# A change to a kernel

A Trainium2 kernel in Tile for eight cores. Each change is traced through the code before it is run; then its result is given, and at the end why.

## The inputs

From the reference program:

~~~python
kernel_name = 'mk_xattn_seq_d2_seqx_r4_da6764'
~~~

The reference program's inputs, by name, type and shape, before any split over the cores:

~~~text
x: bfloat16 [8, 512, 256]
ctx_768: bfloat16 [8, 64, 192]
L0_xattn_ln1_w: bfloat16 [256]
L0_xattn_ln1_b: bfloat16 [256]
L0_xattn_ln2_w: bfloat16 [192]
L0_xattn_ln2_b: bfloat16 [192]
L0_xattn_ln3_w: bfloat16 [256]
L0_xattn_ln3_b: bfloat16 [256]
L0_xattn_Wq: bfloat16 [256, 256]
L0_xattn_Wkv: bfloat16 [192, 512]
L0_xattn_Wproj: bfloat16 [256, 256]
L0_xattn_bproj: bfloat16 [256]
L0_xattn_W1: bfloat16 [256, 1024]
L0_xattn_b1: bfloat16 [1024]
L0_xattn_W2: bfloat16 [1024, 256]
L0_xattn_b2: bfloat16 [256]
L1_xattn_Wq1: bfloat16 [256, 1024]
L1_xattn_Wk1: bfloat16 [256, 1024]
L1_xattn_Wv1: bfloat16 [256, 1024]
L1_xattn_Wo1: bfloat16 [1024, 256]
L1_xattn_bo1: bfloat16 [256]
L1_xattn_Wq2: bfloat16 [256, 1024]
L1_xattn_Wk2: bfloat16 [192, 1024]
L1_xattn_Wv2: bfloat16 [192, 1024]
L1_xattn_Wo2: bfloat16 [1024, 256]
L1_xattn_bo2: bfloat16 [256]
L1_xattn_Wp: bfloat16 [256, 2048]
L1_xattn_bp: bfloat16 [2048]
L1_xattn_Wf: bfloat16 [1024, 256]
L1_xattn_bf: bfloat16 [256]
L1_xattn_g1: bfloat16 [256]
L1_xattn_b1: bfloat16 [256]
L1_xattn_g2: bfloat16 [256]
L1_xattn_b2: bfloat16 [256]
L1_xattn_g3: bfloat16 [256]
L1_xattn_b3: bfloat16 [256]
~~~

## The kernel

This version passes the check below.

~~~python
from contextlib import nullcontext
from types import SimpleNamespace
from concourse import mybir
from concourse.libnrt import (
    PhysicalAddress,
    get_dma_mask_from_physical,
    logical_to_physical_core_id,
)
from concourse.masks import make_identity
BF = mybir.dt.bfloat16
F32 = mybir.dt.float32
AF = mybir.ActivationFunctionType
ALU = mybir.AluOpType
AX = mybir.AxisListType
CORES = ("core_a", "core_b", "hbm")
GROUP = [list(range(8))]
EPS = 1e-5
T = 512
NC = 4
D = 256
def input_shard_spec():
    return {"x": (CORES, None, None), "ctx_768": (CORES, None, None)}
def run(gen):
    for _ in gen:
        pass
def steps(gen, n):
    for _ in range(n):
        if next(gen, "end") == "end":
            return False
    return True
def seq(*gens):
    for g in gens:
        yield from g
def par(*gens):
    gens = list(gens)
    while gens:
        for g in list(gens):
            if next(g, "end") == "end":
                gens.remove(g)
            else:
                yield
def weave(a, b, ratio=1.0):
    acc = 0.0
    for _ in a:
        acc += ratio
        n, acc = int(acc), acc - int(acc)
        steps(b, n)
        yield
    yield from b
def kernel(tc, ins, outs):
    nc = tc.nc
    out = outs[0]
    pe, act, dve, pool, sp = nc.tensor, nc.scalar, nc.vector, nc.gpsimd, nc.sync
    with (
        tc.sbuf_pool(name="const", bufs=1) as cp,
        tc.sbuf_pool(name="w", bufs=1) as wp,
        tc.sbuf_pool(name="work", bufs=1) as sb,
        tc.sbuf_pool(name="small", bufs=4) as sm,
        tc.psum_pool(name="psum", bufs=1) as pp,
        tc.manual_schedule(engines={mybir.EngineType.Pool, mybir.EngineType.SP}),
    ):
        def ps(kind, which, shape, dt=F32):
            tag = kind + str(which)
            return pp.tile(shape, dt, name=tag, tag=tag)
        mhalf = cp.tile([128, 4], F32, name="mhalf")
        dve.memset(mhalf[:], -0.5)
        warm = cp.tile([128, 1], F32, name="warm")
        act.activation(warm[:], mhalf[:, 0:1], AF.Exp)
        ident = cp.tile([128, 128], BF, name="ident")
        make_identity(nc, ident[:])
        mask = cp.tile([128, 8], BF, name="mask")
        dve.memset(mask[:], 1.0)
        pool.affine_select(out=mask[:], in_=mask[:], pattern=[[-16, 8]], compare_op=ALU.is_ge, fill=0.0, base=0, channel_multiplier=1)
        pool.affine_select(out=mask[:], in_=mask[:], pattern=[[16, 8]], compare_op=ALU.is_ge, fill=0.0, base=15, channel_multiplier=-1)
        ones = cp.tile([128, 1], BF, name="ones")
        dve.memset(ones[:], 1.0)
        x_in = sb.tile([128, NC, D], BF, name="x_in")
        xv = ins["x"][0, :, :].rearrange("(c p) d -> p c d", p=128)
        ctx = sb.tile([64, 192], BF, name="ctx")
        v2rows = cp.tile([4, 96], BF, name="v2rows")
        vec_groups = (
            (("L0_xattn_ln1_w", 2), ("L0_xattn_ln1_b", 2)),
            (("L0_xattn_ln3_w", 2), ("L0_xattn_ln3_b", 2), ("L0_xattn_b1", 8), ("L1_xattn_g1", 2), ("L1_xattn_b1", 2)),
            (("L1_xattn_g2", 2), ("L1_xattn_b2", 2), ("L1_xattn_g3", 2), ("L1_xattn_b3", 2), ("L1_xattn_bp", 16)),
        )
        vrows, vtile, vcol = [], [], {}
        for gi, group in enumerate(vec_groups):
            n = sum(k for _, k in group)
            vrows.append(cp.tile([n if gi < 2 else 128, 128], BF, name="vrows%d" % gi))
            vtile.append(cp.tile([128, n], F32, name="vecs%d" % gi))
            r = 0
            for name, k in group:
                vcol[name] = (gi, r, k)
                r += k
        pool.memset(vrows[2][:], 0.0)
        def load_vec(name):
            gi, r, k = vcol[name]
            sp.dma_start(out=vrows[gi][r:r + k, :], in_=ins[name][:].rearrange("(r p) -> r p", p=128))
        def load_vecs(gi):
            for name, _ in vec_groups[gi]:
                load_vec(name)
        def load_w(name, p):
            src = ins[name]
            k, m = src.shape
            t = wp.tile([p, k // p, m], BF, name="w_" + name)
            sp.dma_start(out=t[:], in_=src[:, :].rearrange("(k p) m -> p k m", p=p))
            return t
        bias_bc = {}
        def load_bc(name):
            t = cp.tile([128, D], BF, name="bb_" + name)
            sp.dma_start(out=t[:], in_=ins[name][None, :].to_broadcast([128, D]))
            bias_bc[name] = t
        sp.dma_start(out=x_in[:, 0:2], in_=xv[:, 0:2])
        sp.dma_start(out=ctx[:], in_=ins["ctx_768"][0, :, :])
        load_vecs(0)
        sp.dma_start(out=x_in[:, 2:4], in_=xv[:, 2:4])
        sp.dma_start(out=v2rows[0:2, :], in_=ins["L0_xattn_ln2_w"][:].rearrange("(r p) -> r p", p=96))
        sp.dma_start(out=v2rows[2:4, :], in_=ins["L0_xattn_ln2_b"][:].rearrange("(r p) -> r p", p=96))
        Wkv = load_w("L0_xattn_Wkv", 96)
        Wq = load_w("L0_xattn_Wq", 128)
        Wk2 = load_w("L1_xattn_Wk2", 96)
        Wq2 = load_w("L1_xattn_Wq2", 128)
        Wproj = load_w("L0_xattn_Wproj", 128)
        load_bc("L0_xattn_bproj")
        W1 = load_w("L0_xattn_W1", 128)
        load_vecs(1)
        load_bc("L0_xattn_b2")
        W2 = load_w("L0_xattn_W2", 128)
        load_bc("L1_xattn_bo1")
        Wk1 = load_w("L1_xattn_Wk1", 128)
        Wq1 = load_w("L1_xattn_Wq1", 128)
        Wv1 = load_w("L1_xattn_Wv1", 128)
        load_vecs(2)
        Wv2 = load_w("L1_xattn_Wv2", 96)
        Wo1 = load_w("L1_xattn_Wo1", 128)
        load_bc("L1_xattn_bo2")
        Wo2 = load_w("L1_xattn_Wo2", 128)
        load_bc("L1_xattn_bf")
        Wp = load_w("L1_xattn_Wp", 128)
        Wf = load_w("L1_xattn_Wf", 128)
        vbd0 = cp.tile([128, 8, 34], BF, name="vbd0")
        dve.memset(vbd0[:], 0.0)
        dve.memset(vbd0[0:64, :, 16:17], 1.0)
        dve.memset(vbd0[64:128, :, 33:34], 1.0)
        vbd2 = cp.tile([128, 8, 130], BF, name="vbd2")
        dve.memset(vbd2[:], 0.0)
        dve.memset(vbd2[0:64, :, 64:65], 1.0)
        dve.memset(vbd2[64:128, :, 129:130], 1.0)
        kbd2 = sb.tile([128, 8, 128], BF, name="kbd2")
        dve.memset(kbd2[:], 0.0)
        last = {}
        def heat(kind, w, n):
            t = ps(kind, w, [128, 512])
            for _ in range(n):
                pe.matmul(t[:], lhsT=ident[:], rhs=vbd2[:, 0:4, 0:128], start=True, stop=True)
        def build_vecs(gi, which):
            n = vtile[gi].shape[1]
            t = ps("m", which, [128, n], BF)
            pe.transpose(t[:], vrows[gi][0:n, :], ident[0:n, 0:n])
            dve.tensor_copy(vtile[gi][:], t[:])
        def col(name, i):
            gi, r, _ = vcol[name]
            return vtile[gi][:, r + i:r + i + 1]
        def rows_stats(src, n, npart):
            st = sm.tile([npart, n, 6], F32, name="st", tag="st%d" % npart)
            mv = sm.tile([npart, n, 2], F32, name="mv", tag="mv%d" % npart)
            rs = sm.tile([npart, n], F32, name="rs", tag="rs%d" % npart)
            for c in range(n):
                dve.bn_stats(st[:, c], src(c))
                dve.bn_aggr(mv[:, c], st[:, c])
            dve.tensor_scalar(out=rs[:], in0=mv[:, :, 1], scalar1=EPS, scalar2=None, op0=ALU.add)
            pool.tensor_tensor(out=rs[:], in0=rs[:], in1=mhalf[0:npart, 0:n], op=ALU.pow)
            return mv, rs
        def rows_apply(dst, src, n, mv, rs):
            for c in range(n):
                last["xn"] = dve.tensor_scalar(out=dst(c), in0=src(c), scalar1=mv[:, c, 0:1], scalar2=rs[:, c:c + 1], op0=ALU.subtract, op1=ALU.mult)
        def rows_norm(dst, src, n, npart):
            rows_apply(dst, src, n, *rows_stats(src, n, npart))
        class Group:
            def __init__(self, c0, n, w):
                self.c0, self.n, self.w, self.W = c0, n, w, n * 128
                self.chunks = range(c0, c0 + n)
                self.toks = slice(c0 * 128, (c0 + n) * 128)
        def layernorm_T(x, xT, h, gname, bname, after=None):
            urgent = h is GB and gname == "L1_xattn_g1"
            xn = sm.tile([128, h.n, D], BF, name="xn", tag="xn", bufs=3)
            with tc.high_priority(offset=400) if urgent else nullcontext():
                mv, rs = rows_stats(lambda c: x[:, h.c0 + c], h.n, 128)
            if after is not None:
                after()
            if "on" in last and gname in ("L1_xattn_g2", "L1_xattn_g3"):
                yield
                with tc.issue_after(last["on"].ins):
                    rows_apply(lambda c: xn[:, c], lambda c: x[:, h.c0 + c], h.n, mv, rs)
            else:
                with tc.high_priority(offset=400) if urgent else nullcontext():
                    rows_apply(lambda c: xn[:, c], lambda c: x[:, h.c0 + c], h.n, mv, rs)
            yield
            tp = ps("m", h.w, [128, 2, h.W], BF)
            with tc.high_priority(offset=400) if urgent else nullcontext():
                for c in range(h.n):
                    for k in range(2):
                        pe.transpose(tp[:, k, c * 128:(c + 1) * 128], xn[:, c, k * 128:(k + 1) * 128], ident[:])
                for k in range(2):
                    last["aff"] = dve.tensor_scalar(out=xT[:, k, h.toks], in0=tp[:, k], scalar1=col(gname, k), scalar2=col(bname, k), op0=ALU.mult, op1=ALU.add)
            yield
        def residual(res, x, h, bias):
            for c in h.chunks:
                pool.tensor_tensor(out=res[:, c], in0=x[:, c], in1=bias_bc[bias][:], op=ALU.add)
        def out_proj(xo, lhsT, W, nk, res, h):
            for c in h.chunks:
                y = ps("om"[(c - h.c0) % 2], h.w, [128, D])
                for k in range(nk):
                    pe.matmul(y[:], lhsT=lhsT[:, k, c * 128:(c + 1) * 128], rhs=W[:, k, :], start=k == 0, stop=k == nk - 1)
                dve.tensor_tensor(out=xo[:, c], in0=y[:], in1=res[:, c], op=ALU.add)
                yield
        def token_tile(name, tag, bufs):
            return sb.tile([128, NC, D], F32, name=name, tag=tag, bufs=bufs)
        def feat_tile(name, n, tag, bufs):
            return sb.tile([128, n, T], BF, name=name, tag=tag, bufs=bufs)
        yT = sb.tile([96, 2, 2, 64], BF, name="yT")
        cT = sb.tile([96, 2, 2, 64], BF, name="cT")
        kbd0 = sb.tile([128, 2, 8, 64], BF, name="kbd0")
        vecs2 = cp.tile([96, 4], F32, name="vecs2")
        def ctx_branch():
            v2ps = ps("o", 1, [96, 4], BF)
            pe.transpose(v2ps[:], v2rows[:], ident[0:4, 0:4])
            dve.tensor_copy(vecs2[:], v2ps[:])
            yn = sb.tile([64, 192], BF, name="yn")
            rows_norm(lambda c: yn[:], lambda c: ctx[:], 1, 64)
            cps = ps("m", 1, [96, 2, 2, 64], BF)
            for k in range(2):
                pe.transpose(cps[:, 0, k], yn[:, k * 96:(k + 1) * 96], ident[0:64, 0:64])
                pe.transpose(cps[:, 1, k], ctx[:, k * 96:(k + 1) * 96], ident[0:64, 0:64])
            yield
            for k in range(2):
                act.activation(yT[:, k], cps[:, 0, k][:, None, :].to_broadcast([96, 2, 64]), AF.Identity, bias=vecs2[:, 2 + k:3 + k], scale=vecs2[:, k:k + 1])
            for r in range(2):
                act.copy(cT[:, :, r], cps[:, 1])
            yield
            kps = ps("s", 1, [128, 2, 64])
            for m in range(2):
                for k in range(2):
                    pe.matmul(kps[:, m], lhsT=Wkv[:, k, m * 128:(m + 1) * 128], rhs=yT[:, k, 0], start=k == 0, stop=k == 1)
            for m in range(2):
                dve.tensor_tensor(
                    out=kbd0[:, m],
                    in0=kps[:, m][:, None, :].to_broadcast([128, 8, 64]),
                    in1=mask[:][:, :, None].to_broadcast([128, 8, 64]),
                    op=ALU.mult,
                )
            yield
            vp0 = ps("o", 1, [128, 8, 2, 16])
            for k in range(2):
                pe.matmul(vp0[:].rearrange("p a b c -> p (a b c)"), lhsT=yT[:, k].rearrange("p a b -> p (a b)"), rhs=Wkv[:, k, 256:512], start=k == 0, stop=k == 1)
            act.copy(vbd0[0:64, :, 0:16], vp0[0:64, :, 0])
            act.copy(vbd0[64:128, :, 17:33], vp0[64:128, :, 1])
            yield
        Mx = cp.tile([128, 2, 8, 128], BF, name="Mx")
        WqT = sb.tile([128, 8, D], BF, name="WqT", tag="P", bufs=3)
        def fold_keys(w):
            kp2 = ps("s", w, [128, 8, 64])
            for m in range(8):
                for k in range(2):
                    pe.matmul(kp2[:, m], lhsT=Wk2[:, k, m * 128:(m + 1) * 128], rhs=cT[:, k, 0], start=k == 0, stop=k == 1)
            act.copy(kbd2[0:64, :, 0:64], kp2[0:64])
            act.copy(kbd2[64:128, :, 64:128], kp2[64:128])
        def fold_wq(w, m):
            wt = ps("s", w, [128, 4, D], BF)
            for u in range(4):
                for k in range(2):
                    pe.transpose(wt[:, u, k * 128:(k + 1) * 128], Wq2[:, k, (m + u) * 128:(m + u + 1) * 128], ident[:])
            act.copy(WqT[:, m:m + 4], wt[:])
        def fold_mx(w, m):
            mp = ps("s", w, [128, 2, 4, 128])
            for k in range(2):
                for u in range(4):
                    pe.matmul(mp[:, k, u], lhsT=WqT[:, m + u, k * 128:(k + 1) * 128], rhs=kbd2[:, m + u], start=True, stop=True)
            act.copy(Mx[:, 0, m:m + 4], mp[:, 0])
            dve.tensor_copy(Mx[:, 1, m:m + 4], mp[:, 1])
        def fold_v(w):
            vp2 = ps("s", w, [128, 2, 4, 2, 64])
            for h in range(2):
                for k in range(2):
                    pe.matmul(vp2[:, h].rearrange("p a b c -> p (a b c)"), lhsT=cT[:, k].rearrange("p a b -> p (a b)"), rhs=Wv2[:, k, h * 512:(h + 1) * 512], start=k == 0, stop=k == 1)
                act.copy(vbd2[0:64, 4 * h:4 * h + 4, 0:64], vp2[0:64, h, :, 0])
                dve.tensor_copy(vbd2[64:128, 4 * h:4 * h + 4, 65:129], vp2[64:128, h, :, 1])
        rden = cp.tile([128, 3, 64], F32, name="rden")
        flag = cp.tile([1, 1], mybir.dt.int32, name="flag")
        mybad = cp.tile([128, 2], BF, name="mybad")
        allbad = cp.tile([128, 8, 2], BF, name="allbad")
        def check_range():
            cl = sm.tile([128, 3, 64], F32, name="cl", tag="xn", bufs=3)
            bad = sm.tile([128, 1], F32, name="bad", tag="bad", bufs=1)
            dve.tensor_scalar(out=cl[:], in0=rden[:], scalar1=1e-20, scalar2=1e20, op0=ALU.max, op1=ALU.min)
            dve.tensor_tensor(out=cl[:], in0=cl[:], in1=rden[:], op=ALU.not_equal)
            dve.tensor_reduce(out=bad[:], in_=cl[:], op=ALU.max, axis=AX.XY)
            dve.tensor_copy(mybad[:], bad[:].to_broadcast([128, 2]))
        def count_bad():
            fp = ps("m", 0, [1, 16])
            pe.matmul(fp[:], lhsT=ones[:], rhs=allbad[:].rearrange("p r f -> p (r f)"), start=True, stop=True)
            n = sm.tile([1, 1], F32, name="nbad", tag="nbad", bufs=1)
            dve.tensor_reduce(out=n[:], in_=fp[:], op=ALU.add, axis=AX.X)
            dve.tensor_copy(flag[:], n[:])
        def shifted_exp(terms, g, scale, dst):
            s = ps("s", 0, [128, 512])
            w = 512 // len(terms)
            for i, pairs in enumerate(terms):
                for k, (l, r) in enumerate(pairs):
                    pe.matmul(s[:, i * w:(i + 1) * w], lhsT=l, rhs=r, start=k == 0, stop=k == len(pairs) - 1)
            sv = s[:].rearrange("p (g k) -> p g k", g=g)
            mx = sm.tile([128, g], F32, name="mx", tag="mx", bufs=1)
            dve.tensor_reduce(out=mx[:], in_=sv, op=ALU.max, axis=AX.X)
            sd = sm.tile([128, 512], F32, name="sd", tag="gs", bufs=3)
            dve.tensor_tensor(out=sd[:].rearrange("p (g k) -> p g k", g=g), in0=sv, in1=mx[:][:, :, None].to_broadcast([128, g, 512 // g]), op=ALU.subtract)
            pb = sm.tile([128, 512], BF, name="pb", tag="xn", bufs=3)
            act.activation(pb[:], sd[:], AF.Exp, scale=scale)
            tp = ps("s", 1, [128, 4, 128], BF)
            for b in range(4):
                pe.transpose(tp[:, b], pb[:, b * 128:(b + 1) * 128], ident[:])
            if len(dst.shape) == 4:
                dve.tensor_copy(dst, tp[:].rearrange("p (a b) q -> p a b q", b=2))
            else:
                dve.tensor_copy(dst, tp[:])
        GA, GB = Group(0, 2, 0), Group(2, 2, 1)
        G1, G2 = Group(2, 1, 1), Group(3, 1, 1)
        def stages(safe):
            def inv(i, o, n):
                if safe:
                    return sm.tile([128, n], F32, name="rs%d" % i, tag="rs%d" % i)[:]
                return rden[:, i, o:o + n]
            def inv1(h, m):
                if safe:
                    return sm.tile([128, h.n, 2], F32, name="rs1", tag="rs1")[:]
                return rden[:, 1].rearrange("p (c m u) -> p c m u", c=NC, m=8)[:, h.c0:h.c0 + h.n, m]
            x1 = token_tile("x1", "xo", 2)
            res0 = token_tile("res0", "res", 3)
            qT0 = feat_tile("qT0", 2, "oT0", 2)
            P0 = feat_tile("P0", 8, "Px", 1)
            oT0 = feat_tile("oT0", 2, "oT0", 2)
            xTa = feat_tile("xTa", 2, "xT", 3)
            def ln1(h):
                yield from layernorm_T(x_in, xTa, h, "L0_xattn_ln1_w", "L0_xattn_ln1_b")
            def l0_attn(h):
                q = ps("m", h.w, [128, 2, h.W])
                for m in range(2):
                    for k in range(2):
                        pe.matmul(q[:, m], lhsT=Wq[:, k, m * 128:(m + 1) * 128], rhs=xTa[:, k, h.toks], start=k == 0, stop=k == 1)
                dve.tensor_copy(qT0[:, :, h.toks], q[:])
                residual(res0, x_in, h, "L0_xattn_bproj")
                yield
                if safe:
                    for c in h.chunks:
                        cs = slice(c * 128, c * 128 + 128)
                        for m in range(2):
                            shifted_exp([[(qT0[:, m, cs], kbd0[:, m].rearrange("p a b -> p (a b)"))]], 8, 0.25, P0[:, 4 * m:4 * m + 4, cs])
                s = None if safe else ps("s", h.w, [128, 4, h.W])
                for j in range(0, 0 if safe else 8, 4):
                    for u in range(4):
                        m, o = (j + u) // 4, ((j + u) % 4) * 2
                        pe.matmul(s[:, u], lhsT=kbd0[:, m, o:o + 2].rearrange("p a b -> p (a b)"), rhs=qT0[:, m, h.toks], start=True, stop=True)
                    act.activation(P0[:, j:j + 4, h.toks], s[:], AF.Exp, scale=0.25)
                    if h is GB and j:
                        act.activation(warm[:], P0[:, 7, T - 1:T], AF.Gelu)
                    yield
                o = ps("s", h.w, [128, 2, 512])
                for u, c in enumerate(h.chunks):
                    for j in range(8):
                        pe.matmul(o[:, u, 34 * j:34 * j + 34], lhsT=P0[:, j, c * 128:(c + 1) * 128], rhs=vbd0[:, j], start=True, stop=True)
                ov = o[:, :, 0:272].rearrange("p c (h e) -> p c h e", e=17)
                r = inv(0, h.c0 * 16, 32).rearrange("p (c h) -> p c h", c=2)
                dve.reciprocal(r, ov[:, :, :, 16])
                on = sm.tile([128, 2, 16, 16], BF, name="on0", tag="xn", bufs=3)
                for u in range(2):
                    dve.tensor_tensor(out=on[:, u], in0=ov[:, u, :, 0:16], in1=r[:, u, :, None].to_broadcast([128, 16, 16]), op=ALU.mult)
                yield
                otp = ps("m", h.w, [128, 2, h.W], BF)
                for u in range(2):
                    for k in range(2):
                        pe.transpose(otp[:, k, u * 128:(u + 1) * 128], on[:, u, 8 * k:8 * k + 8].rearrange("p a b -> p (a b)"), ident[:])
                dve.tensor_copy(oT0[:, :, h.toks], otp[:])
                yield from out_proj(x1, oT0, Wproj, 2, res0, h)
            x2 = token_tile("x2", "xo", 2)
            res1 = token_tile("res1", "res", 3)
            xTb = feat_tile("xTb", 2, "xT", 3)
            hT = feat_tile("hT", 8, "hT", 1)
            def ln3(h):
                yield from layernorm_T(x1, xTb, h, "L0_xattn_ln3_w", "L0_xattn_ln3_b", lambda: residual(res1, x1, h, "L0_xattn_b2"))
            def l0_ffn(h):
                hp = ps("s", h.w, [128, 4, h.W])
                for m in range(0, 8, 4):
                    for u in range(4):
                        for k in range(2):
                            pe.matmul(hp[:, u], lhsT=W1[:, k, (m + u) * 128:(m + u + 1) * 128], rhs=xTb[:, k, h.toks], start=k == 0, stop=k == 1)
                    for u in range(4):
                        act.activation(hT[:, m + u, h.toks], hp[:, u], AF.Gelu, bias=col("L0_xattn_b1", m + u))
                    if h is GB and m and not safe:
                        act.activation(warm[:], hT[:, 7, T - 1:T], AF.Exp)
                    yield
                yield from out_proj(x2, hT, W2, 8, res1, h)
            x3 = token_tile("x3", "xo", 2)
            res2 = token_tile("res2", "res", 3)
            xTc = feat_tile("xTc", 2, "xT", 3)
            qT = feat_tile("qT", 8, "qT", 2)
            kT = feat_tile("kT", 8, "qT", 2)
            oT = feat_tile("oT", 8, "oT", 2)
            v1 = sb.tile([128, NC, 16, 65], BF, name="v1", tag="v1")
            def ln_g1(h):
                yield from layernorm_T(x2, xTc, h, "L1_xattn_g1", "L1_xattn_b1", lambda: residual(res2, x2, h, "L1_xattn_bo1"))
            def proj_pair(dst, W, m, h, kind, w, eng):
                q = ps(kind, w, [128, 2, h.W])
                for u in range(2):
                    for k in range(2):
                        pe.matmul(q[:, u], lhsT=W[:, k, (m + u) * 128:(m + u + 1) * 128], rhs=xTc[:, k, h.toks], start=k == 0, stop=k == 1)
                if eng is act:
                    act.copy(dst[:, m:m + 2, h.toks], q[:])
                else:
                    dve.tensor_copy(dst[:, m:m + 2, h.toks], q[:])
            def proj_v(c, g, kind, w, eng):
                v = ps(kind, w, [128, 8, 64])
                for k in range(2):
                    pe.matmul(v[:].rearrange("p a b -> p (a b)"), lhsT=xTc[:, k, c * 128:(c + 1) * 128], rhs=Wv1[:, k, g * 512:(g + 1) * 512], start=k == 0, stop=k == 1)
                if eng is act:
                    act.copy(v1[:, c, 8 * g:8 * g + 8, 0:64], v[:])
                else:
                    dve.tensor_copy(v1[:, c, 8 * g:8 * g + 8, 0:64], v[:])
            def scores(m, h):
                P = sb.tile([128, 2, 4, h.W], BF, name="P", tag="P", bufs=3)
                if safe:
                    for c in h.chunks:
                        cs = slice((c - h.c0) * 128, (c - h.c0 + 1) * 128)
                        for u in range(2):
                            r = slice(64 * u, 64 * u + 64)
                            shifted_exp([[(qT[r, m, c * 128:c * 128 + 128], kT[r, m, :])]], 1, 0.125, P[:, u, :, cs])
                    return P
                nk = 512 // h.W
                for kk in range(4 // nk):
                    s = ps("s", kk if h.n == 2 else m % 2, [128, 2, nk, h.W])
                    for kc in range(nk):
                        for u in range(2):
                            r = slice(64 * u, 64 * u + 64)
                            kcol = (nk * kk + kc) * 128
                            pe.matmul(s[:, u, kc], lhsT=kT[r, m, kcol:kcol + 128], rhs=qT[r, m, h.toks], start=True, stop=True)
                    last["exp"] = act.activation(P[:, :, nk * kk:nk * kk + nk], s[:], AF.Exp, scale=0.125)
                return P
            def pv(m, h, P):
                on = sm.tile([128, h.n, 2, 64], BF, name="on1", tag="on1", bufs=2)
                o = ps("o", h.w, [128, h.n, 2, 65])
                for c in range(h.n):
                    for u in range(2):
                        for kc in range(4):
                            pe.matmul(o[:, c, u], lhsT=P[:, u, kc, c * 128:(c + 1) * 128], rhs=v1[:, kc, 2 * m + u], start=kc == 0, stop=kc == 3)
                r = inv1(h, m)
                dve.reciprocal(r, o[:, :, :, 64])
                last["on"] = dve.tensor_tensor(out=on[:], in0=o[:, :, :, 0:64], in1=r[:, :, :, None].to_broadcast([128, h.n, 2, 64]), op=ALU.mult)
                tp = ps("m", h.w, [128, h.W], BF)
                for c in range(h.n):
                    pe.transpose(tp[:, c * 128:(c + 1) * 128], on[:, c].rearrange("p a b -> p (a b)"), ident[:])
                dve.tensor_copy(oT[:, m, h.toks], tp[:])
            def self_attn(h, extra):
                prev = None
                for m in range(8):
                    P = scores(m, h)
                    yield
                    for e in extra.get(m, ()):
                        e()
                        yield
                    if prev is not None:
                        pv(m - 1, h, prev)
                        yield
                    prev = P
                pv(7, h, prev)
                yield
            x4 = token_tile("x4", "xo", 2)
            res3 = token_tile("res3", "res", 3)
            xTd = feat_tile("xTd", 2, "xT", 3)
            P2 = feat_tile("P2", 8, "Px", 1)
            oT2 = feat_tile("oT2", 8, "oT", 2)
            def ln_g2(h):
                yield from layernorm_T(x3, xTd, h, "L1_xattn_g2", "L1_xattn_b2", lambda: residual(res3, x3, h, "L1_xattn_bo2"))
            def cross_attn(h):
                if safe:
                    for c in h.chunks:
                        cs = slice(c * 128, c * 128 + 128)
                        for m in range(0, 8, 4):
                            shifted_exp([[(xTd[:, k, cs], Mx[:, k, m + u]) for k in range(2)] for u in range(4)], 8, 0.125, P2[:, m:m + 4, cs])
                nm = (1024 if h is G2 else 512) // h.W
                for m in range(0, 0 if safe else 8, nm):
                    s = ps("s" if h is G2 else "mo"[m // nm % 2], h.w, [128, nm, h.W])
                    for u in range(nm):
                        for k in range(2):
                            pe.matmul(s[:, u], lhsT=Mx[:, k, m + u], rhs=xTd[:, k, h.toks], start=k == 0, stop=k == 1)
                    act.activation(P2[:, m:m + nm, h.toks], s[:], AF.Exp, scale=0.125)
                    yield
                for c in h.chunks:
                    on = sm.tile([128, 16, 64], BF, name="on2", tag="on2", bufs=2)
                    wide = h is G2 and not safe
                    if wide:
                        o = ps("s", 1, [128, 16, 64])
                        d = ps("o", h.w, [128, 16])
                        for j in range(8):
                            v = vbd2[:, j].rearrange("p (a b) -> p a b", b=65)
                            pe.matmul(o[:, 2 * j:2 * j + 2].rearrange("p a b -> p (a b)"), lhsT=P2[:, j, c * 128:(c + 1) * 128], rhs=v[:, :, 0:64], start=True, stop=True)
                            last["pv"] = pe.matmul(d[:, 2 * j:2 * j + 2], lhsT=P2[:, j, c * 128:(c + 1) * 128], rhs=v[:, :, 64], start=True, stop=True)
                        r = inv(2, c * 16, 16)
                        dve.reciprocal(r, d[:])
                        for j0 in (0, 8):
                            dve.tensor_tensor(out=on[:, j0:j0 + 8], in0=o[:, j0:j0 + 8], in1=r[:, j0:j0 + 8][:, :, None].to_broadcast([128, 8, 64]), op=ALU.mult)
                        yield
                    for j0, n in () if wide else ((0, 3), (3, 3), (6, 2)):
                        o = ps("o", h.w, [128, 6, 65])
                        for j in range(n):
                            pe.matmul(o[:, 2 * j:2 * j + 2].rearrange("p a b -> p (a b)"), lhsT=P2[:, j0 + j, c * 128:(c + 1) * 128], rhs=vbd2[:, j0 + j], start=True, stop=True)
                        r = inv(2, c * 16 + 2 * j0, 2 * n)
                        dve.reciprocal(r, o[:, 0:2 * n, 64])
                        dve.tensor_tensor(out=on[:, 2 * j0:2 * j0 + 2 * n], in0=o[:, 0:2 * n, 0:64], in1=r[:, :, None].to_broadcast([128, 2 * n, 64]), op=ALU.mult)
                        yield
                    tp = ps("m", h.w, [128, 8, 128], BF)
                    for k in range(8):
                        pe.transpose(tp[:, k], on[:, 2 * k:2 * k + 2].rearrange("p a b -> p (a b)"), ident[:])
                    if wide:
                        dve.tensor_copy(oT2[:, 0:4, c * 128:(c + 1) * 128], tp[:, 0:4])
                        dve.tensor_copy(oT2[:, 4:8, c * 128:(c + 1) * 128], tp[:, 4:8])
                    else:
                        act.copy(oT2[:, :, c * 128:(c + 1) * 128], tp[:])
                    yield
                yield from out_proj(x4, oT2, Wo2, 8, res3, h)
            res4 = token_tile("res4", "res", 3)
            xTe = feat_tile("xTe", 2, "xT", 3)
            hT2 = feat_tile("hT2", 8, "hT", 1)
            def ln_g3(h):
                yield from layernorm_T(x4, xTe, h, "L1_xattn_g3", "L1_xattn_b3", lambda: residual(res4, x4, h, "L1_xattn_bf"))
            def geglu_chunk(h):
                gi, row, _ = vcol["L1_xattn_bp"]
                def half(t, m):
                    pe.matmul(t, lhsT=vrows[gi][:], rhs=ident[:, row + m:row + m + 4][:, :, None].to_broadcast([128, 4, 128]), start=True, stop=False)
                    for u in range(4):
                        for k in range(2):
                            pe.matmul(t[:, u], lhsT=Wp[:, k, (m + u) * 128:(m + u + 1) * 128], rhs=xTe[:, k, h.toks], start=False, stop=u == 3 and k == 1)
                gs = sm.tile([128, 8, 128], BF, name="gs", tag="gs", bufs=3)
                g = ps("s", h.w, [128, 8, 128])
                for m in (0, 4):
                    half(g[:, m:m + 4], 8 + m)
                    act.activation(gs[:, m:m + 4], g[:, m:m + 4], AF.Gelu)
                yield
                a = ps("s", h.w, [128, 8, 128]) if h is G1 else None
                for i, m in enumerate((0, 4)):
                    t = ps("om"[i], h.w, [128, 4, 128])[:] if a is None else a[:, m:m + 4]
                    half(t, m)
                    dve.tensor_tensor(out=hT2[:, m:m + 4, h.toks], in0=t, in1=gs[:, m:m + 4], op=ALU.mult)
                    yield
            def geglu(h):
                if h.n == 1:
                    yield from geglu_chunk(h)
                    return
                nm, na = 1024 // h.W, 512 // h.W
                g = ps("s", h.w, [128, nm, h.W])
                for m in range(0, 8, nm):
                    gs = sm.tile([128, nm, h.W], BF, name="gs", tag="gs", bufs=3)
                    for u in range(nm):
                        for k in range(2):
                            pe.matmul(g[:, u], lhsT=Wp[:, k, 1024 + (m + u) * 128:1024 + (m + u + 1) * 128], rhs=xTe[:, k, h.toks], start=k == 0, stop=k == 1)
                    for u in range(nm):
                        act.activation(gs[:, u], g[:, u], AF.Gelu, bias=col("L1_xattn_bp", 8 + m + u))
                    yield
                    for v in range(0, nm, na):
                        a = ps("mo"[v // na % 2], h.w, [128, na, h.W])
                        for w in range(na):
                            for k in range(2):
                                pe.matmul(a[:, w], lhsT=Wp[:, k, (m + v + w) * 128:(m + v + w + 1) * 128], rhs=xTe[:, k, h.toks], start=k == 0, stop=k == 1)
                        for w in range(na):
                            dve.scalar_tensor_tensor(out=hT2[:, m + v + w, h.toks], in0=a[:, w], scalar=col("L1_xattn_bp", m + v + w), in1=gs[:, v + w], op0=ALU.add, op1=ALU.mult)
                        yield
            return SimpleNamespace(**locals())
        yo = sb.tile([128, NC, D], BF, name="yo")
        ov = out[:, :, :].rearrange("r (c p) d -> p c r d", p=128)
        every = sb.tile([128, NC, 8, D], BF, name="every")
        def again():
            last.clear()
            g = stages(True)
            dve.memset(g.v1[:, :, :, 64:65], 1.0)
            for stage in (g.ln1, g.l0_attn, g.ln3, g.l0_ffn, g.ln_g1):
                for h in (GA, GB):
                    run(stage(h))
            for h in (GA, GB):
                for m in range(0, 8, 2):
                    g.proj_pair(g.kT, Wk1, m, h, "m", 0, dve)
                    g.proj_pair(g.qT, Wq1, m, h, "m", 1, dve)
            for c in range(NC):
                for v in range(2):
                    g.proj_v(c, v, "m", v, dve)
            for h in (GA, GB):
                run(g.self_attn(h, {}))
            for h in (GA, GB):
                run(out_proj(g.x3, g.oT, Wo1, 8, g.res2, h))
            for stage in (g.ln_g2, g.cross_attn, g.ln_g3, g.geglu):
                for h in (GA, GB):
                    run(stage(h))
            for h in (GA, GB):
                run(out_proj(yo, g.hT2, Wf, 8, g.res4, h))
            with tc.collective(replica_groups=GROUP, shared_outs=[every[:]], sems=NC) as cc:
                for c in range(NC):
                    cc.remote_dma_broadcast_einops(every[:, c], yo[:, c], remote_sem=cc.sems[c], repeat="R p f -> S p R f")
                for c in range(NC):
                    cc.wait_inc(cc.sems[c], 16, acquire=[every[:, c]])
            for c in range(NC):
                sp.dma_start(out=ov[:, c], in_=every[:, c])
        f = stages(False)
        dve.memset(f.v1[:, :, :, 64:65], 1.0)
        build_vecs(0, 0)
        heat("s", 0, 8)
        ctxg = ctx_branch()
        A = seq(f.ln1(GA), f.l0_attn(GA), f.ln3(GA), f.l0_ffn(GA), f.ln_g1(GA))
        B = seq(f.ln1(GB), f.l0_attn(GB), f.ln3(GB), f.l0_ffn(GB), f.ln_g1(GB))
        steps(A, 1)
        steps(ctxg, 1)
        steps(A, 1)
        steps(B, 1)
        heat("s", 0, 3)
        steps(ctxg, 1)
        steps(A, 1)
        run(ctxg)
        steps(A, 2)
        steps(B, 2)
        build_vecs(1, 1)
        steps(A, 1)
        steps(B, 2)
        steps(A, 2)
        fold_keys(0)
        heat("s", 0, 4)
        steps(A, 1)
        steps(B, 1)
        fold_wq(0, 0)
        steps(A, 1)
        steps(B, 2)
        steps(A, 1)
        steps(B, 1)
        steps(A, 1)
        steps(A, 2)
        fold_wq(1, 4)
        steps(B, 1)
        steps(A, 1)
        steps(B, 2)
        steps(A, 1)
        build_vecs(2, 0)
        steps(B, 2)
        for i, m in enumerate(range(0, 8, 2)):
            f.proj_pair(f.kT, Wk1, m, GA, "mo"[i % 2], 0, act)
            f.proj_pair(f.qT, Wq1, m, GA, "om"[i % 2], 0, dve)
            if i == 0:
                steps(B, 1)
        for c in range(2):
            for g in range(2):
                f.proj_v(c, g, "mo"[g], 0, (act, dve)[g])
        steps(B, 1)
        fold_mx(0, 0)
        fold_mx(1, 4)
        fold_v(0)
        run(A)
        run(B)
        pool.memset(every[:], 0.0)
        f.proj_pair(f.kT, Wk1, 0, GB, "m", 1, act)
        for c in (2, 3):
            f.proj_v(c, 0, "o", 1, dve)
        extraA = {
            0: [lambda: f.proj_pair(f.kT, Wk1, 2, GB, "m", 1, dve)],
            1: [lambda: f.proj_pair(f.qT, Wq1, 0, GB, "o", 1, dve)],
            2: [lambda: f.proj_pair(f.kT, Wk1, 4, GB, "m", 1, dve)],
            3: [lambda c=c: f.proj_v(c, 1, "om"[c % 2], 1, dve) for c in (2, 3)],
            4: [lambda: f.proj_pair(f.kT, Wk1, 6, GB, "m", 1, dve)],
            5: [lambda: f.proj_pair(f.qT, Wq1, 2, GB, "o", 1, dve)],
            6: [lambda: f.proj_pair(f.qT, Wq1, 4, GB, "m", 1, dve)],
            7: [lambda: f.proj_pair(f.qT, Wq1, 6, GB, "o", 1, dve)],
        }
        def post(h):
            yield from out_proj(f.x3, f.oT, Wo1, 8, f.res2, h)
            yield from f.ln_g2(h)
            yield from f.cross_attn(h)
            yield from f.ln_g3(h)
        def final(h):
            yield from f.geglu(h)
            yield from out_proj(yo, f.hT2, Wf, 8, f.res4, h)
        run(f.self_attn(GA, extraA))
        pA = post(GA)
        for _ in f.self_attn(G1, {}):
            steps(pA, 1)
        G1.w = 0
        p1, p2 = post(G1), post(G2)
        def first(gen, n):
            for _ in range(n):
                next(gen)
                yield
        run(weave(f.self_attn(G2, {}), par(pA, first(p1, 10)), 1.0))
        steps(p2, 4)
        def send(cc, c):
            for arm in tc.SwitchCoreId([mybir.EngineType.Pool], n=512):
                rank = arm.logical % 8
                me = arm.pa.phys
                dst = logical_to_physical_core_id(arm.logical - rank, arm.node_id_4, trn_type="TRN2")
                pa = PhysicalAddress.from_phys(dst)
                mask = get_dma_mask_from_physical(me, dst)
                cc.remote_dma(every[:, c, rank], yo[:, c], remote_sem=cc.sems[c], pid=pa.pnc, routing_id=arm.pa.rid, dma_engine_mask=mask)
                if rank == 0:
                    cc.wait_inc(cc.sems[c], 4 * 16 + 4 * 8, acquire=[every[:, c]])
        with tc.collective(replica_groups=GROUP, shared_outs=[every[:], allbad[:]], sems=NC + 1) as cc:
            aff = last["aff"]
            steps(p2, 2)
            pv = last["pv"]
            with tc.issue_after(aff.ins):
                run(p1)
            run(p2)
            gA = f.geglu(GA)
            with tc.issue_after(last["exp"].ins), tc.issue_after(aff.ins):
                steps(gA, 4)
                with tc.issue_after(pv.ins):
                    run(gA)
            run(out_proj(yo, f.hT2, Wf, 8, f.res4, GA))
            for c in (0, 1):
                send(cc, c)
                sp.dma_start(out=ov[:, c], in_=every[:, c])
            check_range()
            cc.remote_dma_broadcast_einops(allbad[:], mybad[:], remote_sem=cc.sems[NC], repeat="R p f -> S p R f")
            run(f.geglu(G1))
            run(f.geglu(G2))
            run(out_proj(yo, f.hT2, Wf, 8, f.res4, G1))
            send(cc, 2)
            sp.dma_start(out=ov[:, 2], in_=every[:, 2])
            run(out_proj(yo, f.hT2, Wf, 8, f.res4, G2))
            cc.wait_inc(cc.sems[NC], 16, acquire=[allbad[:]])
            count_bad()
            send(cc, 3)
            sp.dma_start(out=ov[:, 3], in_=every[:, 3])
        bad = nc.values_load(flag[:], min_val=0, max_val=2048)
        with tc.If(bad > 0):
            again()
~~~

## The check

Each version is built for the chip and then run in the instruction-level simulator with its race detector on. The run must end, and the outputs must be finite and agree with the reference within bounds. A version can fail by a data race, a semaphore race, a deadlock, NaN or inf, wrong values, a read of memory that it has not written, or a refusal by the build. The simulator fills memory that was never written with NaN and refuses most reads of bytes that still belong to an earlier tile. Tile gives a tile its slot at its first write; tiles of one tag take their slots in the order in which the code first writes them, while other ready work may be reordered; a deadlock over slots is found when the kernel is built. The race detector takes semaphore waits and drains, with what follows from them, as order. Queue order serves between TensorE's matmuls and transposes, except in the row-tile case below; on another engine it does not order a compute instruction's write after an earlier compute instruction's read, whatever the distance. It also counts as data races, when nothing orders them, two engines on one PSUM bank and 32-partition quadrant, reads included; two matmuls from different row tiles of one tiling mode into one bank and quadrant; and two Pool instructions in which different Q7 cores both read or both write the same 16 partitions, the cores being counted from each operand's start partition. A wait on an engine's compute instruction covers its earlier compute instructions. Most reads of SBUF or PSUM bytes last written under another tensor's name are refused, padding included.

## Change 1, to the kernel above

~~~diff
--- before.py
+++ after.py
@@ -142,10 +142,12 @@
         dve.memset(vbd0[:], 0.0)
         dve.memset(vbd0[0:64, :, 16:17], 1.0)
         dve.memset(vbd0[64:128, :, 33:34], 1.0)
-        vbd2 = cp.tile([128, 8, 130], BF, name="vbd2")
+        vbd2 = cp.tile([128, 8, 128], BF, name="vbd2")
         dve.memset(vbd2[:], 0.0)
-        dve.memset(vbd2[0:64, :, 64:65], 1.0)
-        dve.memset(vbd2[64:128, :, 129:130], 1.0)
+        hsel = cp.tile([128, 2], BF, name="hsel")
+        dve.memset(hsel[:], 0.0)
+        dve.memset(hsel[0:64, 0:1], 1.0)
+        dve.memset(hsel[64:128, 1:2], 1.0)
         kbd2 = sb.tile([128, 8, 128], BF, name="kbd2")
         dve.memset(kbd2[:], 0.0)
         last = {}
@@ -278,13 +280,20 @@
                     pe.matmul(mp[:, k, u], lhsT=WqT[:, m + u, k * 128:(k + 1) * 128], rhs=kbd2[:, m + u], start=True, stop=True)
             act.copy(Mx[:, 0, m:m + 4], mp[:, 0])
             dve.tensor_copy(Mx[:, 1, m:m + 4], mp[:, 1])
+        VW = cp.tile([128, 8, D], BF, name="VW")
         def fold_v(w):
-            vp2 = ps("s", w, [128, 2, 4, 2, 64])
-            for h in range(2):
+            vp2 = ps("s", w, [128, 8, 64])
+            for m in range(8):
                 for k in range(2):
-                    pe.matmul(vp2[:, h].rearrange("p a b c -> p (a b c)"), lhsT=cT[:, k].rearrange("p a b -> p (a b)"), rhs=Wv2[:, k, h * 512:(h + 1) * 512], start=k == 0, stop=k == 1)
-                act.copy(vbd2[0:64, 4 * h:4 * h + 4, 0:64], vp2[0:64, h, :, 0])
-                dve.tensor_copy(vbd2[64:128, 4 * h:4 * h + 4, 65:129], vp2[64:128, h, :, 1])
+                    pe.matmul(vp2[:, m], lhsT=Wv2[:, k, m * 128:(m + 1) * 128], rhs=cT[:, k, 0], start=k == 0, stop=k == 1)
+            act.copy(vbd2[0:64, :, 0:64], vp2[0:64])
+            act.copy(vbd2[64:128, :, 64:128], vp2[64:128])
+        def fold_vw(w, m):
+            vw = ps("s", w, [128, 4, D])
+            for u in range(4):
+                pe.matmul(vw[:, u], lhsT=vbd2[:, m + u], rhs=Wo2[:, m + u, :], start=True, stop=True)
+            act.copy(VW[:, m:m + 2], vw[:, 0:2])
+            dve.tensor_copy(VW[:, m + 2:m + 4], vw[:, 2:4])
         rden = cp.tile([128, 3, 64], F32, name="rden")
         flag = cp.tile([1, 1], mybir.dt.int32, name="flag")
         mybad = cp.tile([128, 2], BF, name="mybad")
@@ -403,7 +412,7 @@
             xTc = feat_tile("xTc", 2, "xT", 3)
             qT = feat_tile("qT", 8, "qT", 2)
             kT = feat_tile("kT", 8, "qT", 2)
-            oT = feat_tile("oT", 8, "oT", 2)
+            oT = feat_tile("oT", 8, "oT", 1)
             v1 = sb.tile([128, NC, 16, 65], BF, name="v1", tag="v1")
             def ln_g1(h):
                 yield from layernorm_T(x2, xTc, h, "L1_xattn_g1", "L1_xattn_b1", lambda: residual(res2, x2, h, "L1_xattn_bo1"))
@@ -475,7 +484,6 @@
             res3 = token_tile("res3", "res", 3)
             xTd = feat_tile("xTd", 2, "xT", 3)
             P2 = feat_tile("P2", 8, "Px", 1)
-            oT2 = feat_tile("oT2", 8, "oT", 2)
             def ln_g2(h):
                 yield from layernorm_T(x3, xTd, h, "L1_xattn_g2", "L1_xattn_b2", lambda: residual(res3, x3, h, "L1_xattn_bo2"))
             def cross_attn(h):
@@ -493,38 +501,27 @@
                     act.activation(P2[:, m:m + nm, h.toks], s[:], AF.Exp, scale=0.125)
                     yield
                 for c in h.chunks:
-                    on = sm.tile([128, 16, 64], BF, name="on2", tag="on2", bufs=2)
+                    cs = slice(c * 128, (c + 1) * 128)
                     wide = h is G2 and not safe
+                    d = ps("o", h.w, [128, 16])
+                    for j in range(8):
+                        pe.matmul(d[:, 2 * j:2 * j + 2], lhsT=P2[:, j, cs], rhs=hsel[:], start=True, stop=True)
+                    r = inv(2, c * 16, 16)
+                    dve.reciprocal(r, d[:])
+                    rb = sm.tile([128, 16], BF, name="rb", tag="rb", bufs=2)
+                    dve.tensor_copy(rb[:], r)
+                    t = ps("s", h.w, [128, 8, 128]) if wide else None
+                    for b in range(2):
+                        v = t[:, 4 * b:4 * b + 4] if wide else ps("mo"[b], h.w, [128, 4, 128])[:]
+                        for u in range(4):
+                            j = 4 * b + u
+                            last["pv"] = pe.matmul(v[:, u], lhsT=rb[:, 2 * j:2 * j + 2][:, :, None].to_broadcast([128, 2, 64]), rhs=ident[:], start=True, stop=True)
+                        dve.tensor_tensor(out=P2[:, 4 * b:4 * b + 4, cs], in0=v, in1=P2[:, 4 * b:4 * b + 4, cs], op=ALU.mult)
+                        if not wide:
+                            yield
                     if wide:
-                        o = ps("s", 1, [128, 16, 64])
-                        d = ps("o", h.w, [128, 16])
-                        for j in range(8):
-                            v = vbd2[:, j].rearrange("p (a b) -> p a b", b=65)
-                            pe.matmul(o[:, 2 * j:2 * j + 2].rearrange("p a b -> p (a b)"), lhsT=P2[:, j, c * 128:(c + 1) * 128], rhs=v[:, :, 0:64], start=True, stop=True)
-                            last["pv"] = pe.matmul(d[:, 2 * j:2 * j + 2], lhsT=P2[:, j, c * 128:(c + 1) * 128], rhs=v[:, :, 64], start=True, stop=True)
-                        r = inv(2, c * 16, 16)
-                        dve.reciprocal(r, d[:])
-                        for j0 in (0, 8):
-                            dve.tensor_tensor(out=on[:, j0:j0 + 8], in0=o[:, j0:j0 + 8], in1=r[:, j0:j0 + 8][:, :, None].to_broadcast([128, 8, 64]), op=ALU.mult)
                         yield
-                    for j0, n in () if wide else ((0, 3), (3, 3), (6, 2)):
-                        o = ps("o", h.w, [128, 6, 65])
-                        for j in range(n):
-                            pe.matmul(o[:, 2 * j:2 * j + 2].rearrange("p a b -> p (a b)"), lhsT=P2[:, j0 + j, c * 128:(c + 1) * 128], rhs=vbd2[:, j0 + j], start=True, stop=True)
-                        r = inv(2, c * 16 + 2 * j0, 2 * n)
-                        dve.reciprocal(r, o[:, 0:2 * n, 64])
-                        dve.tensor_tensor(out=on[:, 2 * j0:2 * j0 + 2 * n], in0=o[:, 0:2 * n, 0:64], in1=r[:, :, None].to_broadcast([128, 2 * n, 64]), op=ALU.mult)
-                        yield
-                    tp = ps("m", h.w, [128, 8, 128], BF)
-                    for k in range(8):
-                        pe.transpose(tp[:, k], on[:, 2 * k:2 * k + 2].rearrange("p a b -> p (a b)"), ident[:])
-                    if wide:
-                        dve.tensor_copy(oT2[:, 0:4, c * 128:(c + 1) * 128], tp[:, 0:4])
-                        dve.tensor_copy(oT2[:, 4:8, c * 128:(c + 1) * 128], tp[:, 4:8])
-                    else:
-                        act.copy(oT2[:, :, c * 128:(c + 1) * 128], tp[:])
-                    yield
-                yield from out_proj(x4, oT2, Wo2, 8, res3, h)
+                yield from out_proj(x4, P2, VW, 8, res3, h)
             res4 = token_tile("res4", "res", 3)
             xTe = feat_tile("xTe", 2, "xT", 3)
             hT2 = feat_tile("hT2", 8, "hT", 1)
@@ -656,6 +653,8 @@
         fold_mx(0, 0)
         fold_mx(1, 4)
         fold_v(0)
+        fold_vw(1, 0)
+        fold_vw(0, 4)
         run(A)
         run(B)
         pool.memset(every[:], 0.0)
@@ -690,7 +689,7 @@
             for _ in range(n):
                 next(gen)
                 yield
-        run(weave(f.self_attn(G2, {}), par(pA, first(p1, 10)), 1.0))
+        run(weave(f.self_attn(G2, {}), par(pA, first(p1, 8)), 1.0))
         steps(p2, 4)
         def send(cc, c):
             for arm in tc.SwitchCoreId([mybir.EngineType.Pool], n=512):
~~~

### Trace

1. Hunks in order.
 - `vbd2` goes from [128,8,130] to [128,8,128] with no ones columns; a new const `hsel` [128,2] takes their role.
 - A new const `VW` [128,8,256] BF is added. `fold_v` is rewritten (PSUM tag s), and `fold_vw` is new (tag s, SBUF `Wo2`, `vbd2`).
 - Tag `oT` drops to one buffer and `oT2` is removed.
 - The `cross_attn` tail is rewritten: `d` on tag o, new `rb` on tag rb, `t` on tag s or `v` on tags m/o, in-place scaling of `P2`, and `out_proj` with `P2` and `VW`.
 - There are two `fold_vw` calls, and `first(p1, 10)` becomes `first(p1, 8)`.

2. `vbd2` and its readers. `heat` reads `vbd2[:, 0:4, 0:128]`, a [128,4,128] operand that fits the 128-wide rows exactly, and it comes after the whole-tile memset. The old slices 64:65 and 129:130 have no reader left that needs their ones, because the old reads of them went with the block. `hsel` is zeroed in full, then rows 0:64 of column 0 and rows 64:128 of column 1 get 1.0, so every byte is written before use.

3. `fold_v(0)`. `vp2` is [128,8,64] F32, 2048 bytes, one bank.
 - For m=0, `lhsT=Wv2[:, k, 0:128]` (96 rows, 128 columns) and `rhs=cT[:, k, 0]` (96 by 64) give rows (u,e) by 64 keys. m=4 takes columns 512:640 and m=7 takes 896:1024, the end of `Wv2`.
 - Do the eight groups break each other's bits in the one bank? Each group runs k=0 (start) then k=1 and is closed before the next start clears the bank's bits. The Trainium skill's PSUM page says only bits are cleared, not data, so finished columns survive.
 - Both copies out are on ScalarE. They fill the two diagonal blocks, and the off-diagonal blocks keep the memset zeros.

4. `fold_vw`. `lhsT=vbd2[:, m+u]` has K=(u,e) and M=(u,key); `rhs=Wo2[:, m+u, :]` has K=128 rows of head pair m+u and N=256. The result is V times Wo2 per head, [(u,key),256].
 - `vw` is [128,4,256] F32, 4096 bytes, two banks. Each matmul fills 1 KiB and none crosses a bank.
 - ScalarE reads `vw[:, 0:2]` (bank 0) and VectorE reads `vw[:, 2:4]` (bank 1), so there is no shared bank.
 - Calls (1,0) and (0,4) write `VW` blocks 0:4 and 4:8, which is all of it. `Wo2` comes from a DMA on SP that waits for nothing these folds produce; PE only waits for it.
 - Is tag s1 held by B's `hp` at this point? `fold_mx(1, 4)` already takes s1 just before, with B at the same step, and nothing advances B in between.

5. Space. `oT` loses an 8 KiB buffer and `on2` loses two of 2 KiB. `VW` adds 4 KiB, `rb` adds two small slots, and `vbd2` shrinks. The total falls. PSUM stays at m0, m1, o0, o1 with one bank each and s0, s1 with two: 8 banks.

6. `oT` at one buffer. Within `f`, only `oT` uses the tag. `again()` writes `g.oT` inside the `If`, after the last read of `f.oT` by `out_proj(f.x3, f.oT, ...)`. No cycle of slots arises.

7. `cross_attn` mathematics. `d[:, 2j:2j+2]` is `P2[:, j, cs]` transposed times `hsel`: token rows, two head sums. `r` is its reciprocal in `rden[:, 2, c*16:c*16+16]`; c=0..3 covers all 64 columns, so `check_range` reads nothing unwritten.
 - `rb` is the BF copy. For j, `lhsT=rb[:, 2j:2j+2][:, :, None].to_broadcast([128, 2, 64])` has K=tokens and M=2*64=128; with `rhs=ident` the output at (u,key), token is `rb[token, 2j+u]`. That is the layout of `P2[:, j, cs]`.
 - The product is normalised probability, and `out_proj` sums over eight blocks with `VW`. The extra rounding is one BF step on r and one on P, similar in size to the old BF `on`.

8. Is that stationary operand legal? It is three-dimensional with a zero inner step, a form no earlier `lhsT` has. The SBUF page states that operands are step/count pairs in up to four dimensions, with the partition from dim 0. This one keeps dim 0 as 128 rows, and the column count is 128. The fast weight load range of column steps, -1023 to 1024, includes 0. The builder's own check on `lhsT` is not printed, so this remains a small residual risk.

9. PSUM slots in `cross_attn`.
 - Non-wide: `d` on o, then `v` on m (b=0), a yield, then `v` on o (b=1). `d` was last read by the reciprocal, upstream of `rb`, so the o slot frees.
 - Wide: the score tile on s1 is read by the Exp, then `t` takes s1. `t` spans two banks, so VectorE reads bank 0 while PE writes bank 1. `d` is on o1.
 - The tensor_tensor has one PSUM input, one SBUF input, and an output identical in pattern to that SBUF input. The prior PE reads of `P2` for `d` precede through reciprocal, `rb` and `v`, a real dependency chain.

10. Yield counts. p1: `out_proj` 1, `ln_g2` 3 (the `"on" in last` branch), scores 2, chunk 2, total 8; the old sum was 1+3+2+4=10. Matches `first(p1, 8)`.
 - p2: 4 steps, then `steps(p2, 2)` takes scores (nm=8, one yield) and the wide chunk, so `last["pv"]` is set before `pv = last["pv"]`.
 - pA: 2+3+4+4+2+3=18. `self_attn(G1)` yields 1+14+1=16, leaving pA inside `ln_g3`; the weave's 16 steps cover the remaining 2+8.

11. Does the shift hurt shared tags? In the weave, pA and p1 share m0/o0, but no PSUM tile lives across a yield in them; `self_attn(G2)` uses s0/s1, o1, m1. `rb` lives across one yield; pA is past `cross_attn` by then, and two slots suffice. `last["aff"]` at the collective is still G2's `ln_g2`. The issue_after edges all point backward in the code.

12. Safe path. `inv` returns an `sm` tile [128,16]; `wide` is False, `P2` comes from `shifted_exp`, and the rest is as in step 9.

13. Weighing. No race, slot cycle, unwritten read or numeric fault was found. The riskiest new access is the zero-step stationary operand of `rb`; `.to_broadcast([128, 2, 64])` gives it exactly 128 columns on 128 rows, matching `v[:, u]`. The forecast is a pass, with a build refusal of that operand as the main alternative.

Verdict before the run: it passes the check (chance of passing: 83 in 100).

### Result

The version was refused by the build.

~~~text
AssertionError: matmul: the stationary operand (lhsT) lowers to [[16, 128], [1, 2], [0, 64]], which must be a [K, M] pattern with exactly one free dimension (got 3 dims including the partition dim); slice or rearrange lhsT so its free dims merge (the compiler back end: "RHS AP can only have one free dimension")
~~~

## Trying a fix

Step 8 names this operand and leaves it as a risk. The message's 16 is the row of `rb`, 128 its partitions, 2 the heads, 0 and 64 the repeat; steps 1 and 0 cannot merge. The repeat must be stored, so that the 128 columns lie side by side.

~~~diff
--- before.py
+++ after.py
@@ -509,6 +509,6 @@
                     r = inv(2, c * 16, 16)
                     dve.reciprocal(r, d[:])
-                    rb = sm.tile([128, 16], BF, name="rb", tag="rb", bufs=2)
-                    dve.tensor_copy(rb[:], r)
+                    rb = sm.tile([128, 16, 64], BF, name="rb", tag="rb", bufs=2)
+                    dve.tensor_copy(rb[:], r[:, :, None].to_broadcast([128, 16, 64]))
                     t = ps("s", h.w, [128, 8, 128]) if wide else None
                     for b in range(2):
@@ -516,5 +516,5 @@
                         for u in range(4):
                             j = 4 * b + u
-                            last["pv"] = pe.matmul(v[:, u], lhsT=rb[:, 2 * j:2 * j + 2][:, :, None].to_broadcast([128, 2, 64]), rhs=ident[:], start=True, stop=True)
+                            last["pv"] = pe.matmul(v[:, u], lhsT=rb[:, 2 * j:2 * j + 2].rearrange("p a b -> p (a b)"), rhs=ident[:], start=True, stop=True)
                         dve.tensor_tensor(out=P2[:, 4 * b:4 * b + 4, cs], in0=v, in1=P2[:, 4 * b:4 * b + 4, cs], op=ALU.mult)
                         if not wide:
~~~

Each `lhsT` becomes 128 adjacent columns of a stored [128, 16, 64] tile, one free dimension, as the transposes of `on` already had. The values stay the same. Two `rb` slots now take 4 KiB, what `on2` took, and the loss of one 8 KiB `oT` buffer still outweighs the 4 KiB of `VW`. Slots and yields do not move. A fault that the refusal hid, in ordering or in the bounds, is the remaining risk. Chance of passing: 87 in 100.

The patched version passed the check.

The run confirms that the build takes the stored `rb` and that the outputs agree; the patched version was not run on a chip. The patch cures the fault and keeps the in-place scaling of `P2` and the product `VW`. It gives up the small `rb`, whose slots now hold 4 KiB together. No other printed `lhsT` needs mending. That the safe path ran is not shown, and no hunk was tested alone.

## Why change 1 failed

The rule comes from the build's message: a stationary operand is a [K, M] pattern with one free dimension. Before the change, the reciprocals were broadcast only as VectorE inputs, and every multi-axis `lhsT` was stored contiguously and merged by `rearrange`.

On a chip. The build refuses this version, so no program exists and nothing reaches a chip.

The trace in hindsight. Step 8 reached the right operand, even noting it was "a form no earlier `lhsT` has", but it set the risk low on rules about something else. The four-dimensional operand pattern is a general statement. The fast-weight-load range of -1023 to 1024 speaks of one column step, which this operand does not have. The count of 128 columns was taken as support for legality, and step 13 repeated it, though it kept a build refusal of that operand as the main alternative.

The kernel before the change gave the hint. Its multi-axis stationary operands are merged first, as in `lhsT=cT[:, k].rearrange("p a b -> p (a b)")`. The repeated context is even stored twice, by `act.copy(cT[:, :, r], cps[:, 1])`, which makes this merge possible; the patched version does the same for `rb`. The broadcast in `geglu_chunk` sits on `rhs`, with the plain `lhsT=vrows[gi][:]` as its partner.

The yield counts of step 10 recount correctly, and the total of step 5 still falls with the larger `rb`. Step 7 undercounts the added rounding: besides `r` and `P2`, the product stored in `VW` is rounded to BF as well. The run of the patched version shows that the outputs stay within the bounds all the same. It does not show that the safe path of step 12 was taken.

To carry over. When a change puts a broadcast or multi-axis view on a matmul's `lhsT`, write out its step and count pairs and check that the free dimensions merge into one. A broadcast accepted on `rhs` or on a VectorE input does not show that it is legal as the stationary operand.
